# A change to a kernel

A Trainium2 kernel in raw Bass. Each change is traced through the code before it is run; then its result is given, and at the end why.

## The inputs

From the reference program:

~~~python
kernel_name = 'mk_decoder_postln_d1_seqx_r4_14c534'
~~~

The reference program's inputs, by name, type and shape:

~~~text
x: float32 [4, 512, 256]
ctx_1024: float32 [4, 512, 256]
L0_attn_Wq: float32 [256, 128]
L0_attn_Wk: float32 [256, 128]
L0_attn_Wg1: float32 [256, 16]
L0_attn_Wg2: float32 [16, 128]
L0_attn_Wv: float32 [256, 256]
L0_attn_Wg: float32 [256, 256]
L0_attn_bg: float32 [256]
L0_attn_Wo: float32 [256, 256]
L0_xattn_W_q: float32 [256, 256]
L0_xattn_W_k: float32 [256, 256]
L0_xattn_W_v: float32 [256, 256]
L0_xattn_W_o: float32 [256, 256]
L0_xattn_b_o: float32 [256]
L0_ffn_W_r: float32 [256, 256]
L0_ffn_W_k: float32 [256, 256]
L0_ffn_W_v: float32 [256, 256]
L0_ffn_mu_r: float32 [256]
L0_ffn_mu_k: float32 [256]
~~~

## The kernel

This version passes the check below. Parts that the changes do not touch are left out, as marked.

~~~python
from contextlib import ExitStack
import concourse.bass as bass
from concourse import mybir
ALU = mybir.AluOpType
ACT = mybir.ActivationFunctionType
F32 = mybir.dt.float32
BF16 = mybir.dt.bfloat16
AX = mybir.AxisListType
P = 128
B, S, D = 4, 512, 256
H = 16
DK, DV = 8, 16
HD = 16
ND = D // P
NT = S // P
NG = H // 4
EPS = 1e-5
LAG = 5
SLOTS_K = [0, 0, 1, 1, 0, 2]
SLOTS_Q = [0, 1, 0, 1, 2, 0]
VQ = 4
VE = DV // VQ
# ... lines 23 to 28 stand in the diff
SIDE_USES = {
    (0, 0): ("V0", "b", 2), (0, 1): ("V1", "b", 1),
    (1, 0): ("gv0", "r", 0), (1, 1): ("gv1", "r", 2), (1, 2): ("mean", "o", 1), (1, 3): ("gg1", "r", 0),
    (2, 0): ("y0", "f", 2), (2, 1): ("y1", "f", 1), (2, 2): ("var", "o", 0), (2, 3): ("gg", "r", 2),
    (3, 0): ("gq", "r", 1), (3, 1): ("gk", "r", 0), (3, 2): ("K0", "o", 2), (3, 3): ("K1", "o", 1),
    (4, 0): ("t0", "f", 0), (4, 1): ("t1", "f", 2), (4, 2): ("gy0", "o", 1), (4, 3): ("gy1", "o", 0),
    (5, 3): ("r0", "f", 1), (6, 0): ("gt0", "o", 0), (6, 1): ("gt1", "o", 2), (6, 2): ("r1", "f", 1),
    (7, 0): ("Q0", "o", 2), (7, 1): ("Q1", "o", 0), (8, 1): ("f0", "f", 0), (8, 3): ("f1", "f", 1),
    (11, 3): ("w0", "f", 1), (12, 3): ("w1", "f", 1),
# ... lines 38 to 45 left out
    return 7 if s < 0 else 0
MAXIMA = {}
for _which, _slot, _quarters, _heads in (("b", 0, 10 * NT, range(LAG, H)), ("o", 10, 5 * NT, range(LAG))):
    _tiles = [(_h, _i) for _h in _heads for _i in range(NT)]
    for _q in range(_quarters):
        MAXIMA[_slot + _q // NT, _q % NT] = [(_which, *_tile) for _tile in _tiles[
# ... lines 52 to 57 stand in the diff
        if batch is None:
            return
        uses[bank] = uses.get(bank, 0) + 1
        if name not in ("o0", "o1"):
            signals[bank] = signals.get(bank, 0) + 1
        at[name, batch] = (bank, uses[bank], signals.get(bank, 0))
    for s in STEPS:
        stage = dict(zip("robfe", stages(s)))
        r = stage["r"]
        for n in range(H):
            for i in range(NT):
                slot = n - scan_slot(s)
                if (slot, i) in ((1, 1), (5, 1)):
                    use(f"o{slot // 4}", stage["r"], scan_bank(s, "o"))
                if r is not None and n == gate_slot(r) and i % 2 == 1:
                    use(f"gz{i // 2}", r, 1)
                if r is not None and (n, i) == decay_slot(s):
# ... lines 75 to 81 stand in the diff
                    which, g = ROWS[n, i]
                    use(f"mr{g}", stage[which], 3)
# ... lines 84 to 89 stand in the diff
FIRST = 1
def count(per, b, n):
    return b * per + (n + FIRST)
def build(nc, t):
    ctx = ExitStack()
    with ctx:
# ... lines 96 to 98 left out
        def sem(name):
            counting.append(ctx.enter_context(nc.semaphore(name)))
            return counting[-1]
        banks = [ctx.enter_context(nc.psum_tensor(f"bank{i}", [P, 512], F32)) for i in range(8)]
        full = [sem(f"bank{i}_full") for i in range(8)]
        free = [sem(f"bank{i}_free") for i in range(8)]
# ... lines 105 to 108 left out
        wv = sb("wv", [P, ND, D])
        wg = sb("wg", [P, ND, D])
        bg = sb("bg", [P, ND])
        wo = sb("wo", [P, ND, D])
        xwq = sb("xwq", [P, ND, D])
        xwk = sb("xwk", [P, ND, D])
        xwv = sb("xwv", [P, ND, D])
        xwo = sb("xwo", [P, NG, D])
        xbo = sb("xbo", [P, D])
        fwr = sb("fwr", [P, ND, D])
        fwk = sb("fwk", [P, ND, D])
        fwv = sb("fwv", [P, ND, D])
        mur = sb("mur", [P, ND])
        muk = sb("muk", [P, ND])
        hsel = sb("hsel", [P, 2, 32])
        mavg = sb("mavg", [P, P])
        ident = sb("ident", [P, P])
        identb = sb("identb", [P, P], BF16)
        eps = sb("eps", [P, 1])
        one = sb("one", [P, 1])
# ... lines 129 to 145 left out
        x1 = sb("x1", [P, NT, D])
        x1b = sb("x1b", [P, 2, NT, D])
        x1T = sb("x1T", [P, ND, S])
# ... lines 149 to 158 left out
        PT = sb("PT", [P, 2, NT, S])
        den = sb("den", [P, S])
        OT = sb("OT", [P, NG, S])
        x2 = sb("x2", [P, NT, D])
        x2T = sb("x2T", [P, ND, S + 1])
        xr = sb("xr", [P, ND, S])
        xk = sb("xk", [P, ND, S])
        ka = sb("ka", [P, ND, S])
# ... lines 167 to 172 stand in the diff
        w_in = ctx.enter_context(nc.semaphore("w_in"))
        w2_in = ctx.enter_context(nc.semaphore("w2_in"))
        cst = ctx.enter_context(nc.semaphore("cst"))
        ks_set = ctx.enter_context(nc.semaphore("ks_set"))
        xT_in = sem("xT_in"); xt_in = sem("xt_in"); cT_in = sem("cT_in")
        v_32 = sem("v_32"); v_out = sem("v_out"); u_dve = sem("u_dve"); u_pool = sem("u_pool")
        v_in = [sem(f"v_in{q}") for q in range(VQ)]
        kz_abs = sem("kz_abs"); kz_exp = sem("kz_exp"); kz_ln = sem("kz_ln")
        kz_ls = sem("kz_ls");
        z_abs = sem("z_abs"); z_exp = sem("z_exp"); z_ln = sem("z_ln"); z_ls = sem("z_ls"); z_sig = sem("z_sig")
        gate_z = sem("gate_z")
        s_done = sem("s_done"); p_done = sem("p_done"); r_done = sem("r_done")
        o_sq = sem("o_sq"); o_rs = sem("o_rs"); o_gate = sem("o_gate"); gated = sem("gated")
        st_done = [sem(f"st{n}_done") for n in range(3)]
        mv_done = [sem(f"mv{n}_done") for n in range(3)]
        ve_done = [sem(f"ve{n}_done") for n in range(3)]
        rs_done = [sem(f"rs{n}_done") for n in range(3)]
        x1_done = sem("x1_done"); x1b_done = sem("x1b_done")
        K_hi = sem("K_hi"); K_r1 = sem("K_r1"); K_mid = sem("K_mid"); K_lo = sem("K_lo"); K_out = sem("K_out")
        Q_hi = sem("Q_hi"); Q_r1 = sem("Q_r1"); Q_mid = sem("Q_mid"); Q_lo = sem("Q_lo"); Q_out = sem("Q_out")
        K_in = [sem(f"K_in{g}") for g in range(NG)]
        Q_in = [sem(f"Q_in{g}") for g in range(NG)]
        m_step = sem("m_step"); m_parts = sem("m_parts"); m_in = sem("m_in")
        pv_done = sem("pv_done"); d_sh = sem("d_sh"); d_ln = sem("d_ln"); d_inv = sem("d_inv"); normal = sem("normal")
# ... lines 197 to 202 stand in the diff
                  (fwr, "fwr"), (fwk, "fwk"), (fwv, "fwv")]
        W_ALL = 16 * len(loads)
        W2_ALL = 16 * (len(loads2) + 1)
        CST = 8
        out_v = t["out"].rearrange("b (t p) d -> b p t d", p=P)
        xtok_v = t["x"].rearrange("b (t p) d -> b p t d", p=P)
        def full_of(name, b):
            bank, _, signal = USES.get((name, b), (0, 0, 0))
            return full[bank], signal + FIRST
        def free_for(name, b):
            bank, use, _ = USES[name, b]
            return free[bank], use - 1 + FIRST
        def read(name, b):
            bank, use, _ = USES[name, b]
            return free[bank], use + FIRST
        def bank_of(name, b):
            return BANK[name] if b is None else USES[name, b][0]
        def filled(name, b=None):
            return full[bank_of(name, b)]
        def emptied(name, b=None):
            return free[bank_of(name, b)]
        def bank(name, b=None):
            return banks[bank_of(name, b)]
        def tokens(name):
            return bank(name)[:, :].rearrange("p (t n) -> p t n", t=2)
        def product_of(r, e):
            if r == 0:
                return u_dve, e + 1 + FIRST
            made = DV // 2 * (r - 1) + e // 2 + 1
            return (u_dve, DV + made + FIRST) if e % 2 else (u_pool, made + FIRST)
        def values_in(queue, r, q):
# ... lines 234 to 239 stand in the diff
            sp.dma_start(xT[:, :, :], t["xT"][0]).then_inc(xT_in, 16)
            for dst, name in loads:
                sp.dma_start(dst[tuple(slice(None) for _ in dst.shape)], t[name]).then_inc(w_in, 16)
            for s in counting:
                sp.sem_inc(s, FIRST)
            sp.dma_start(cT[:, :, :], t["cT"][0]).then_inc(cT_in, 16)
            for dst, name in loads2:
                sp.dma_start(dst[tuple(slice(None) for _ in dst.shape)], t[name]).then_inc(w2_in, 16)
            sp.dma_start(xbo[:, :], t["xbo"][None, :].broadcast_to([P, D])).then_inc(w2_in, 16)
            sp.dma_start(xtok[:, :, :], xtok_v[0]).then_inc(xt_in, 16)
            def keys_in(b, g):
                sp.wait_ge(ks_set, 3)
                sp.wait_ge(K_out, count(48, b, 48))
                sp.wait_ge(*full_of(f"s{4 * g + 3}.2", b - 1))
                sp.wait_ge(*full_of(f"s{4 * g + 3}.3", b - 1))
                for s, part in enumerate(SLOTS_K):
                    heads = t["k_parts"][b, part, g // 2].rearrange("(h d) n -> d h n", d=HD)
                    sp.dma_start(KS[HD * s:HD * s + HD, 4 * g:4 * g + 4, :],
                                 heads[:, 4 * (g % 2):4 * (g % 2) + 4, :]).then_inc(K_in[g], 16)
            def queries_in(b, g):
                sp.wait_ge(Q_out, count(48, b, 48))
                sp.wait_ge(*full_of(f"s{4 * g + 3}.2", b - 1))
                sp.wait_ge(*full_of(f"s{4 * g + 3}.3", b - 1))
                for s, part in enumerate(SLOTS_Q):
                    heads = t["q_parts"][b, part, g // 2].rearrange("(h d) n -> d h n", d=HD)
                    sp.dma_start(QS[HD * s:HD * s + HD, 4 * g:4 * g + 4, :],
                                 heads[:, 4 * (g % 2):4 * (g % 2) + 4, :]).then_inc(Q_in[g], 16)
            for s in STEPS:
                r, o, b, f, e = stages(s)
                if b is not None:
                    keys_in(b, NG - 1)
                    queries_in(b, NG - 1)
# ... lines 272 to 278 stand in the diff
                    sp.wait_ge(v_32, count(ND, r, ND))
                    sp.dma_start(t["v_rows"][r].rearrange("t p n -> p t n"), full32[:, :, :]).then_inc(v_out, 16)
                    sp.wait_ge(v_out, count(16, r, 16))
                    if r > 0:
                        sp.wait_ge(*product_of(r - 1, DV - 2))
                        sp.wait_ge(*product_of(r - 1, DV - 1))
                    for q in range(2):
                        values_in(sp, r, q)
                if o is not None:
                    for p, part in enumerate((K_hi, K_mid, K_lo)):
                        sp.wait_ge(part, count(1, o, 1))
                        sp.dma_start(t["k_parts"][o, p].rearrange("t p n -> p t n"), parts[:, p, :, :]).then_inc(K_out, 16)
                    keys_in(o, 0)
                    if o + 1 < B:
                        sp.wait_ge(x1_done, count(NT, o, NT))
                        sp.dma_start(xtok[:, :, :], xtok_v[o + 1]).then_inc(xt_in, 16)
                if o is not None:
                    keys_in(o, 1)
                    for p, part in enumerate((Q_hi, Q_mid, Q_lo)):
                        sp.wait_ge(part, count(1, o, 1))
                        sp.dma_start(t["q_parts"][o, p].rearrange("t p n -> p t n"), parts[:, p, :, :]).then_inc(Q_out, 16)
                    queries_in(o, 0)
                    queries_in(o, 1)
                if r is not None and r + 1 < B:
                    sp.wait_ge(*full_of("gz1", r))
                    sp.dma_start(xT[:, :, :], t["xT"][r + 1]).then_inc(xT_in, 16)
# ... lines 305 to 311 stand in the diff
        @block.tensor
        def _(pe):
            pe.wait_ge(w_in, W_ALL)
            pe.wait_ge(cst, CST)
            def project(out, w_of, x_of):
                for k in range(ND):
                    ins = pe.matmul(out, w_of(k), x_of(k), start=(k == 0), stop=(k == ND - 1))
                return ins
            def by_feature(name, b, w, m, x):
                pe.wait_ge(*free_for(name, b))
                project(bank(name)[:, :], lambda k: w[:, k, m * P:(m + 1) * P], lambda k: x[:, k, :]).then_inc(filled(name), 1)
            def by_token(name, b, x, w, m, tiles=ND):
                pe.wait_ge(*free_for(name, b))
                for half in range(2):
                    tt = 2 * m + half
                    for k in range(tiles):
                        ins = pe.matmul(bank(name)[:, half * D:(half + 1) * D], x[:, k, tt * P:(tt + 1) * P],
                                        w[:, k, :], start=(k == 0), stop=(k == tiles - 1))
                ins.then_inc(filled(name), 1)
            def turn(name, b, x, m):
                pe.wait_ge(*free_for(name, b))
                for tt in range(NT):
                    ins = pe.transpose(bank(name)[:, tt * P:(tt + 1) * P], x[:, tt, m * P:(m + 1) * P], ident[:, :])
                ins.then_inc(filled(name), 1)
            def reduce_step(a, e):
                g, j, i = e // 8, (e % 8) // 2, e % 2
                pe.wait_ge(p_done, count(DV, a, e + 1))
                if e % 8 == 0:
                    pe.wait_ge(*free_for(f"o{g}", a))
# ... lines 341 to 363 left out
            def value_row(b, n):
# ... lines 365 to 372 left out
                for j in range(4):
                    ins = pe.matmul(bank(f"pv{g}")[32 * j:32 * j + 32, :], Vs[:, kt, 4 * g + j, :], PT[:, n % 2, j, :],
# ... lines 375 to 399 left out
            def gated_end(o, at, slot):
# ... lines 401 to 427 left out
                if at == (7, 0):
                    pe.wait_ge(*read("gt0", o))
                    pe.wait_ge(*read("gt1", o))
                    by_feature("Q0", o, xwq, 0, x1T)
                if at == (7, 1):
                    by_feature("Q1", o, xwq, 1, x1T)
            def feed_forward(f, at):
                if at == (2, 0):
                    pe.wait_ge(normal, count(NG, f, NG))
                    by_token("y0", f, OT, xwo, 0, NG)
                if at == (2, 1):
                    by_token("y1", f, OT, xwo, 1, NG)
                if at == (4, 0):
                    pe.wait_ge(x2_done, count(NT, f, NT))
                    turn("t0", f, x2, 0)
                if at == (4, 1):
                    turn("t1", f, x2, 1)
                if at == (5, 3):
                    pe.wait_ge(mix_done, count(2, f, 1))
                    by_token("r0", f, xr, fwr, 0)
                if at == (6, 2):
                    by_token("r1", f, xr, fwr, 1)
                if at == (8, 1):
                    pe.wait_ge(mix_done, count(2, f, 2))
                    by_feature("f0", f, fwk, 0, xk)
                if at == (8, 3):
                    by_feature("f1", f, fwk, 1, xk)
                if at == (11, 3):
                    pe.wait_ge(ka2, count(2, f, 2))
# ... lines 457 to 462 stand in the diff
                for n in range(H):
                    for i in range(NT):
                        if b is not None:
                            score_tile(b, n, i)
                        if r is not None:
# ... lines 468 to 475 stand in the diff
                            if stage[which] is not None:
                                max_tile(stage[which], h, tile)
                        if (n, i) in ROWS and stage[ROWS[n, i][0]] is not None:
                            max_rows(stage[ROWS[n, i][0]], ROWS[n, i][1])
                        if i == 1 and n >= 1 and b is not None:
# ... lines 481 to 486 stand in the diff
            act.wait_ge(w_in, W_ALL)
            act.wait_ge(cst, CST)
            def projecting(r, at, slot, decay_at):
                if at in ((1, 2), (1, 3)):
                    m = at[1] - 2
                    act.wait_ge(*full_of(f"gv{m}", r))
                    if m == 0:
                        act.wait_ge(Q_lo, count(1, r - 2, 1) if r >= 2 else FIRST)
                    act.activation(full32[:, m, :], bank(f"gv{m}")[:, :], ACT.Copy).then_inc(emptied(f"gv{m}"), 1)
                    act.wait_ge(*read(f"gv{m}", r))
                    act.sem_inc(v_32, 1)
                if at == (2, 0):
                    act.wait_ge(*full_of("gg1", r))
                    act.activation(kg1[:, :], bank("gg1")[0:16, :], ACT.Copy).then_inc(emptied("gg1"), 1)
                if at == (3, 1):
                    act.wait_ge(*full_of("gg", r))
                    act.activation(kz[:, 0, :], bank("gg")[:, :], ACT.Copy).then_inc(emptied("gg"), 1)
                if at == (3, 2):
                    act.wait_ge(*full_of("gq", r))
                    act.wait_ge(p_done, count(DV, r, 0))
                    act.activation(qT[:, :], bank("gq")[:, :], ACT.Copy).then_inc(emptied("gq"), 1)
                if at == (3, 3):
                    act.wait_ge(*full_of("gk", r))
                    act.wait_ge(s_done, count(DV, r, 0))
                    act.activation(kT[:, :], bank("gk")[:, :], ACT.Copy, scale=float(DK) ** -0.5).then_inc(emptied("gk"), 1)
                if at == (3, 3):
                    act.wait_ge(*read("gg", r))
                    act.wait_ge(s_done, count(DV, r, 0))
                    act.activation(ab[:, 0, :], kz[:, 0, :], ACT.Abs).then_inc(kz_abs, 1)
                if at == (4, 0):
                    act.wait_ge(kz_abs, count(1, r, 1))
                    act.activation(ab[:, 0, :], ab[:, 0, :], ACT.Exp, scale=-1.0).then_inc(kz_exp, 1)
# ... lines 519 to 525 left out
                if at in ((gate_slot(r), 2), (gate_slot(r) + 1, 1)):
# ... lines 527 to 529 left out
                    act.activation(kz[:, 1 + m, :], bank(f"gz{m}")[:, :], ACT.Identity,
                                   bias=bg[:, m:m + 1]).then_inc(emptied(f"gz{m}"), 1)
# ... lines 532 to 551 left out
            def gated_end(o, at):
# ... lines 553 to 584 left out
                if at == (7, 2):
                    for m in range(ND):
                        act.wait_ge(*full_of(f"Q{m}", o))
                        act.wait_ge(K_lo, count(1, o, 1))
                        act.activation(full32[:, m, :], bank(f"Q{m}")[:, :], ACT.Copy,
                                       scale=float(HD) ** -0.5).then_inc(emptied(f"Q{m}"), 1)
# ... lines 591 to 597 left out
            def feed_forward(f, at):
# ... lines 599 to 615 left out
                if at == (9, 2):
                    act.wait_ge(r_exp, count(1, f, 1))
                    act.activation(ra[:, :, :], ra[:, :, :], ACT.Ln, bias=one[:, :]).then_inc(r_ln, 1)
                if at in ((8, 3), (9, 1)):
                    m = at[0] - 8
                    act.wait_ge(*full_of(f"f{m}", f))
                    act.wait_ge(*full_of("w1", f - 1))
                    act.activation(ka[:, m, :], bank(f"f{m}")[:, :], ACT.Relu).then_inc(emptied(f"f{m}"), 1)
                    act.wait_ge(*read(f"f{m}", f))
                    act.activation(ka[:, m, :], ka[:, m, :], ACT.Square).then_inc(ka2, 1)
                if at == (10, 3):
                    act.wait_ge(r_ls, count(1, f, 1))
                    act.activation(ra[:, :, :], ra[:, :, :], ACT.Exp).then_inc(r_sig, 1)
            def max_rows(b, g):
                act.wait_ge(*full_of(f"mr{g}", b))
                act.wait_ge(m_in, count(16 * NG, b, 16 * g))
                act.activation(mrow[:, :], bank(f"mr{g}")[0:48, 0:P // 2].bitcast(BF16), ACT.Copy).then_inc(emptied(f"mr{g}"), 1)
                act.wait_ge(*read(f"mr{g}", b))
                act.dma_start(QS[NS:NR, 4 * g:4 * g + 4, :], mrow[:, :]).then_inc(m_in, 16)
            def exp_tile(b, n, j):
                name = f"s{n}.{j}"
                act.wait_ge(*full_of(name, b))
                if j == 0:
                    act.wait_ge(pv_done, FIRST + max(H * b + n - 1, 0))
                act.activation(PT[:, n % 2, j, :], bank(name)[:, :], ACT.Exp).then_inc(emptied(name), 1)
            def unload(b, g):
                act.wait_ge(pv_done, count(H, b, 4 * (g + 1)))
                act.wait_ge(*full_of("y1", b - 1))
                act.activation(OT[:, g, :], bank(f"pv{g}")[:, :], ACT.Copy).then_inc(emptied(f"pv{g}"), 1)
            def invert(b, g):
                act.wait_ge(d_sh, count(NG, b, g + 1))
# ... lines 647 to 652 stand in the diff
                for n in range(H):
                    group = ((f, NG - 1) if n == 1 else (b, n // 4 - 1)) if n % 4 == 1 else (None, None)
                    for i in range(NT):
                        if i == 0 and group[0] is not None:
# ... lines 657 to 663 stand in the diff
                        if b is not None:
                            exp_tile(b, n, i)
                        if (n, i) in ROWS and stage[ROWS[n, i][0]] is not None:
                            max_rows(stage[ROWS[n, i][0]], ROWS[n, i][1])
                        if i == 2 and group[0] is not None:
                            invert(*group)
                        if n == 0 and i == 3 and b is not None:
                            for m in range(2):
                                act.wait_ge(*full_of(f"V{m}", b))
                                act.wait_ge(pv_done, count(H, b, 0))
# ... lines 674 to 679 stand in the diff
            dve.memset(eps4[:, :], EPS).then_inc(cst, 1)
            dve.memset(zero[:, :], 0.0).then_inc(cst, 1)
            dve.memset(MP[:, :, :], 0.0).then_inc(cst, 1)
            dve.memset(one[:, :], 1.0).then_inc(cst, 1)
            dve.memset(x2T[:, :, 0:1], 0.0).then_inc(cst, 1)
            dve.wait_ge(w_in, W_ALL)
            dve.tensor_copy(identb[:, :], ident[:, :]).then_inc(cst, 1)
# ... lines 687 to 690 left out
            def first_rest(hi, r1, b):
                dve.wait_ge(hi, count(1, b, 1))
                dve.tensor_tensor(full32[:, :, :], full32[:, :, :], parts[:, 0, :, :], ALU.subtract).then_inc(r1, 1)
            def second_rest(mid, lo, b):
                dve.wait_ge(mid, count(1, b, 1))
                dve.tensor_tensor(parts[:, 2, :, :], full32[:, :, :], parts[:, 1, :, :], ALU.subtract).then_inc(lo, 1)
            def statistics(n, src, b):
                for tt in range(NT):
                    ins = dve.bn_stats(st[n][:, tt, :], src[:, tt, :])
                ins.then_inc(st_done[n], 1)
                dve.wait_ge(st_done[n], count(1, b, 1))
                for tt in range(NT):
                    ins = dve.bn_aggr(mv[n][:, tt, :], st[n][:, tt, :])
                ins.then_inc(mv_done[n], 1)
            def norm(n, src, dst, done, b):
                dve.wait_ge(rs_done[n], count(1, b, 1))
                for tt in range(NT):
                    dve.tensor_scalar(dst[:, tt, :], src[:, tt, :], mv[n][:, tt, 0:1], rs[n][:, tt:tt + 1],
                                      ALU.subtract, ALU.mult).then_inc(done, 1)
# ... lines 710 to 737 left out
            def gated_end(o, at):
# ... lines 739 to 748 left out
                if at == (2, 0):
                    dve.wait_ge(*full_of("mean", o))
                    for g in range(ND):
                        ins = dve.tensor_tensor(oS[:, g, :], oS[:, g, :], bank("mean")[:, :], ALU.subtract)
# ... lines 753 to 767 left out
            def feed_forward(f, at):
                xb = x1b[:, f % 2, :, :]
# ... lines 770 to 789 left out
                if at in ((5, 1), (6, 1)):
                    mu, dst = ((mur, xr), (muk, xk))[at[0] - 5]
                    dve.wait_ge(mix_p, count(1, f, 1))
                    dve.wait_ge(*full_of("r1", f - 1))
                    for m in range(ND):
                        ins = dve.scalar_tensor_tensor(dst[:, m, :], xk[:, m, :], mu[:, m:m + 1], x2T[:, m, 0:S],
                                                       ALU.mult, ALU.add)
                    ins.then_inc(mix_done, 1)
                if at == (10, 1):
                    dve.wait_ge(r_ln, count(1, f, 1))
                    dve.scalar_tensor_tensor(ra[:, :, :], rl[:, :, :], 0.0, ra[:, :, :], ALU.min, ALU.subtract)\
                       .then_inc(r_ls, 1)
                if at in ((12, 1), (13, 1)):
                    m = at[0] - 12
                    dve.wait_ge(r_sig, count(1, f, 1))
                    dve.wait_ge(*full_of(f"w{m}", f))
                    dve.tensor_tensor(ra[:, 2 * m:2 * m + 2, :], tokens(f"w{m}"),
                                      ra[:, 2 * m:2 * m + 2, :], ALU.mult).then_inc(emptied(f"w{m}"), 1)
            def last_norm(e, at):
                if at == (0, 2):
                    dve.wait_ge(*read("w1", e))
                    dve.tensor_tensor(ra[:, :, :], ra[:, :, :], x2[:, :, :], ALU.add).then_inc(f_mul, 1)
                if at == (0, 3):
                    dve.wait_ge(f_mul, count(1, e, 1))
                    statistics(2, ra, e)
                if at == (1, 2):
                    norm(2, ra, y3, x3_done, e)
            def max_tile(b, h, i):
                n = f"m{h}.{i}"
                dve.wait_ge(*full_of(n, b))
                if h % 4 == 0 and i == 0:
                    dve.wait_ge(m_parts, count(NG, b - 1, h // 4 + 1) if b else FIRST)
                dve.tensor_reduce(MX[:, NT * h + i:NT * h + i + 1], bank(n)[:, :], AX.X, ALU.max).then_inc(emptied(n), 1)
            def spread(b, g):
                dve.wait_ge(*read(f"pv{g}", b))
                dve.wait_ge(normal, count(NG, b, g))
                dve.stream_shuffle(den[:, :], OT[:, g, :], [HD] * 32).then_inc(d_sh, 1)
# ... lines 827 to 841 stand in the diff
                        if r is not None:
                            projecting(r, (n, i), n - scan_slot(s))
                        for which, h, tile in MAXIMA.get((n, i), []):
                            if stage[which] is not None:
                                max_tile(stage[which], h, tile)
                        if group[0] is not None and i == 1:
# ... lines 848 to 853 stand in the diff
            pool.wait_ge(w_in, W_ALL)
            pool.wait_ge(cst, CST)
            def second_rest(mid, lo, b):
                pool.wait_ge(mid, count(1, b, 1))
                pool.tensor_tensor(parts[:, 2, :, :], full32[:, :, :], parts[:, 1, :, :], ALU.subtract).then_inc(lo, 1)
            def inverse_deviation(n, b):
                pool.wait_ge(mv_done[n], count(1, b, 1))
                pool.tensor_tensor(rs[n][:, :], mv[n][:, :, 1], eps4[:, :], ALU.add).then_inc(ve_done[n], 1)
                pool.wait_ge(ve_done[n], count(1, b, 1))
                pool.tensor_tensor(rs[n][:, :], rs[n][:, :], mhalf[:, :], ALU.pow).then_inc(rs_done[n], 1)
            def projecting(r, at, slot):
                i = at[1]
                if r > 0 and 0 <= slot < DV // 2 and i == 0:
                    e = 2 * slot
                    pool.wait_ge(v_in[e // VE], count(16, r, 16))
                    if e == 0:
                        pool.wait_ge(*read("gk", r))
                        pool.wait_ge(*full_of("var", r - 1))
                    if e >= 2:
                        pool.wait_ge(s_done, count(DV, r, e - 1))
                    pool.tensor_tensor(U[:, e % 2, :], kT[:, :], VB[:, e % VR, :], ALU.mult).then_inc(u_pool, 1)
                done = 2 * slot + i // 2 - 1
                if i % 2 == 1 and 0 <= done < DV - 1:
                    multiply(r, done)
                if (slot, i) == (DV // 2 - 1, NT - 1):
                    multiply(r, DV - 1)
            def multiply(r, e):
                pool.wait_ge(s_done, count(DV, r, e + 1))
                if e == 0:
                    pool.wait_ge(*read("gq", r))
                pool.wait_ge(r_done, count(DV, r, max(e - 1, 0)))
                pool.tensor_tensor(Pq[:, e % 2, :], qT[:, :], St[:, e % 2, :], ALU.mult).then_inc(p_done, 1)
            def gated_end(o, at):
# ... lines 887 to 893 left out
                if at == (3, 1):
                    pool.wait_ge(o_rs, count(1, o, 1))
                    pool.wait_ge(o_gate, count(1, o, 1))
                    pool.tensor_tensor(oS[:, :, :], oS[:, :, :], rsd.unsqueeze(1).broadcast_to([P, ND, S]),
                                       ALU.mult).then_inc(gated, 1)
# ... lines 899 to 902 left out
                if at == (6, 3):
                    pool.wait_ge(w2_in, W2_ALL)
                    pool.wait_ge(x1_done, count(NT, o, NT))
                    pool.wait_ge(x2_done, count(NT, o - 1, 0) if o else FIRST)
                    pool.tensor_tensor(x1b[:, o % 2, :, :], x1[:, :, :], xbo[:, :].unsqueeze(1).broadcast_to([P, NT, D]),
                                       ALU.add).then_inc(x1b_done, 1)
# ... lines 909 to 911 left out
            def max_parts(b, g):
                pool.wait_ge(*read(f"m{4 * g + 3}.{NT - 2}", b))
                pool.wait_ge(*read(f"m{4 * g + 3}.{NT - 1}", b))
                pool.wait_ge(*full_of(f"mr{(g - 1) % NG}", b if g else b - 1))
                m = MX[:, 16 * g:16 * g + 16]
                ops = [lambda: pool.tensor_tensor(MP[:, 0, :], m, zero[:, :], ALU.add),
                       lambda: pool.tensor_tensor(MR[:, 0, :], m, MP[:, 0, :], ALU.subtract),
                       lambda: pool.tensor_tensor(MP[:, 1, :], MR[:, 0, :], zero[:, :], ALU.add)]
                for k, op in enumerate(ops):
                    op().then_inc(m_step, 1)
                    pool.wait_ge(m_step, count(3 * NG, b, 3 * g + k + 1))
                pool.tensor_tensor(MP[:, 2, :], MR[:, 0, :], MP[:, 1, :], ALU.subtract).then_inc(m_parts, 1)
            for s in STEPS:
                r, o, b, f, e = stages(s)
                stage = {"r": r, "o": o, "b": b, "f": f, "e": e}
                for n in range(H):
# ... lines 928 to 936 stand in the diff
                        if r is not None:
                            projecting(r, (n, i), n - scan_slot(s))
def layouts(i):
    import numpy as np
    def rows(w):
        return np.ascontiguousarray(w.reshape(-1, P, w.shape[1]).transpose(1, 0, 2))
    def by_feature(x):
        return np.ascontiguousarray(x.transpose(0, 2, 1).reshape(B, ND, P, S).transpose(0, 2, 1, 3))
    eh = np.arange(D).reshape(H, DV).T.reshape(-1)
    xwo = np.zeros((NG, 4, 32, D), np.float32)
    xwo[:, :, :HD] = i["L0_xattn_W_o"].reshape(NG, 4, HD, D)
# ... lines 948 to 953 left out
    return {
# ... lines 955 to 960 left out
        "xwo": np.ascontiguousarray(xwo.reshape(NG, P, D).transpose(1, 0, 2)), "xbo": i["L0_xattn_b_o"],
        "fwr": rows(i["L0_ffn_W_r"].T), "fwk": rows(i["L0_ffn_W_k"].T), "fwv": rows(i["L0_ffn_W_v"].T),
        "mur": np.ascontiguousarray(i["L0_ffn_mu_r"].reshape(ND, P).T),
        "muk": np.ascontiguousarray(i["L0_ffn_mu_k"].reshape(ND, P).T),
        "hsel": hsel, "mavg": mavg,
        "ident": np.eye(P, dtype=np.float32),
# ... lines 967 to 983 left out
~~~

## The check

Each version is built for the chip and then run in the instruction-level simulator with its race detector on. The run must end, and the outputs must be finite and agree with the reference within bounds. A version can fail by a data race, a semaphore race, a deadlock, NaN or inf, wrong values, a read of memory that it has not written, or a refusal by the build. The simulator fills memory that was never written with NaN and refuses most reads of bytes that still belong to an earlier tile.

## Change 1, to the kernel above

~~~diff
--- before.py
+++ after.py
@@ -23,6 +23,7 @@
 VR = 2 * VE
 NS = 16 * len(SLOTS_K)
 NR = NS + 3
+LAST = B - 1
 STEPS = range(-2, B + 2)
 def stages(s):
     return [x if 0 <= x < B else None for x in (s + 2, s + 1, s, s - 1, s - 2)]
@@ -52,6 +53,9 @@
             _q * len(_tiles) // _quarters:(_q + 1) * len(_tiles) // _quarters]]
 PARTS = {(2, 3): ("b", 1), (6, 2): ("b", 2), (10, 1): ("b", 3), (14, 0): ("o", 0)}
 ROWS = {(3, 2): ("b", 1), (6, 3): ("b", 2), (10, 3): ("b", 3), (14, 3): ("o", 0)}
+TAIL = [("ty0", 0), ("ty1", 2), ("ty2", 3), ("ty3", 4), ("tt0", 1), ("tt1", 5), ("tr0", 6), ("tf0", 0),
+        ("tr1", 2), ("tf1", 3), ("tw0", 4), ("tw1", 1)]
+FIRST_SUMS = {(14, 2): 0, (14, 3): 1, (15, 0): 2, (15, 2): 3}
 def number_uses():
     uses, signals, at = {}, {}, {}
     def use(name, batch, bank):
@@ -75,7 +79,8 @@
                     use("decay", r, 5 if s < 0 else 2)
                 if (n, i) in SIDE_USES:
                     name, which, bank = SIDE_USES[n, i]
-                    use(name, stage[which], bank)
+                    if (which, stage[which]) != ("f", LAST):
+                        use(name, stage[which], bank)
                 for which, h, tile in MAXIMA.get((n, i), []):
                     use(f"m{h}.{tile}", stage[which], 3 + tile % 2)
                 if (n, i) in ROWS:
@@ -84,6 +89,8 @@
                 use(f"s{n}.{i}", stage["b"], 5 + i % 2)
                 if n % 4 == 1 and i == 0:
                     use(f"pv{n // 4}", stage["b"], 7)
+    for name, bank in TAIL:
+        use(name, LAST, bank)
     return at
 USES = number_uses()
 BANK = {name: use[0] for (name, _), use in USES.items()}
@@ -167,6 +174,7 @@
         rl = sb("rl", [P, NT, D])
         ra = xr[:, :, :].rearrange("p a (t n) -> p (a t) n", n=D)
         y3 = rl
+        za = x1T[:, :, :].rearrange("p a (t n) -> p (a t) n", n=D)
         st = [sb(f"st{n}", [P, NT, 6]) for n in range(3)]
         mv = [sb(f"mv{n}", [P, NT, 2]) for n in range(3)]
         rs = [sb(f"rs{n}", [P, NT]) for n in range(3)]
@@ -197,6 +205,7 @@
         x2_done = sem("x2_done"); mix_p = sem("mix_p"); mix_done = sem("mix_done")
         r_abs = sem("r_abs"); r_exp = sem("r_exp"); r_ln = sem("r_ln"); r_ls = sem("r_ls"); r_sig = sem("r_sig")
         ka2 = sem("ka2"); f_mul = sem("f_mul"); x3_done = sem("x3_done"); o_out = sem("o_out")
+        l_ln = sem("l_ln"); l_rs = sem("l_rs"); l_x2T = sem("l_x2T")
         loads = [(wv, "wv"), (wg1, "wg1"), (wg2, "wg2"), (wq, "wq"), (wk, "wk"), (wg, "wg"),
                  (bg, "bg"), (ident, "ident"), (mur, "mur"), (muk, "muk"), (hsel, "hsel"), (mavg, "mavg")]
         loads2 = [(xwk, "xwk"), (wo, "wo"), (xwq, "xwq"), (xwv, "xwv"), (xwo, "xwo"),
@@ -234,6 +243,8 @@
             heads = t["v_rows"][r].rearrange("t (h q e) n -> q (t h) (e n)", q=VQ, e=VE)
             at = VE * (q % 2)
             queue.dma_start(VB[:, at:at + VE, :], heads[q].unsqueeze(1).broadcast_to([H, DK, VE * S])).then_inc(v_in[q], 16)
+        def halves(name):
+            return bank(name)[:, :].rearrange("p (m n) -> p m n", m=2)
         block = ctx.enter_context(nc.Block())
         @block.sync
         def _(sp):
@@ -272,7 +283,7 @@
                 if o is not None and b is not None:
                     sp.wait_ge(*full_of("V1", b))
                     sp.dma_start(cT[:, :, :], t["cT"][o]).then_inc(cT_in, 16)
-                if e is not None:
+                if e is not None and e < LAST:
                     sp.wait_ge(x3_done, count(NT, e, NT))
                     sp.dma_start(out_v[e], y3[:, :, :]).then_inc(o_out, 16)
                 if r is not None:
@@ -305,7 +316,10 @@
                 if o is not None:
                     keys_in(o, 2)
                     queries_in(o, 2)
-            sp.wait_ge(o_out, 16 * B + FIRST)
+            for h in range(2):
+                sp.wait_ge(x3_done, count(NT, LAST, 2 * h + 2))
+                sp.dma_start(out_v[LAST][:, 2 * h:2 * h + 2, :], y3[:, 2 * h:2 * h + 2, :]).then_inc(o_out, 16)
+            sp.wait_ge(o_out, 16 * (B + 1) + FIRST)
             sp.wait_ge(v_out, 16 * B + FIRST)
             sp.wait_ge(K_out, 48 * B + FIRST)
             sp.wait_ge(Q_out, 48 * B + FIRST)
@@ -457,6 +471,46 @@
                     by_token("w0", f, ka, fwv, 0)
                 if at == (12, 3):
                     by_token("w1", f, ka, fwv, 1)
+            def first_sums(tile):
+                name = f"ty{tile}"
+                pe.wait_ge(*free_for(name, LAST))
+                pe.wait_ge(normal, count(NG, LAST, NG - 1))
+                for k in range(NG - 1):
+                    pe.matmul(bank(name)[:, 0:D], OT[:, k, tile * P:(tile + 1) * P], xwo[:, k, :],
+                              start=(k == 0), stop=False)
+            def tail():
+                def turn_half(h):
+                    pe.wait_ge(x2_done, count(NT, LAST, 2 * h + 2))
+                    pe.wait_ge(*free_for(f"tt{h}", LAST))
+                    for m in range(ND):
+                        for tt in range(2):
+                            at = m * D + tt * P
+                            ins = pe.transpose(bank(f"tt{h}")[:, at:at + P], x2[:, 2 * h + tt, m * P:(m + 1) * P], ident[:, :])
+                    ins.then_inc(filled(f"tt{h}"), 1)
+                def mixed_half(h):
+                    pe.wait_ge(mix_done, count(2, LAST, 2 * h + 1))
+                    by_token(f"tr{h}", LAST, xr, fwr, h)
+                    pe.wait_ge(mix_done, count(2, LAST, 2 * h + 2))
+                    pe.wait_ge(*free_for(f"tf{h}", LAST))
+                    for m in range(ND):
+                        for k in range(ND):
+                            ins = pe.matmul(halves(f"tf{h}")[:, m, :], fwk[:, k, m * P:(m + 1) * P],
+                                            xk[:, k, h * D:(h + 1) * D], start=(k == 0), stop=(k == ND - 1))
+                    ins.then_inc(filled(f"tf{h}"), 1)
+                def out_half(h):
+                    pe.wait_ge(ka2, count(2, LAST, h + 1))
+                    by_token(f"tw{h}", LAST, ka, fwv, h)
+                pe.wait_ge(normal, count(NG, LAST, NG))
+                for tile in range(NT):
+                    name = f"ty{tile}"
+                    pe.matmul(bank(name)[:, 0:D], OT[:, NG - 1, tile * P:(tile + 1) * P], xwo[:, NG - 1, :],
+                              start=False, stop=True).then_inc(filled(name), 1)
+                turn_half(0)
+                turn_half(1)
+                mixed_half(0)
+                mixed_half(1)
+                out_half(0)
+                out_half(1)
             for s in STEPS:
                 r, o, b, f, e = stages(s)
                 stage = {"r": r, "o": o, "b": b, "f": f, "e": e}
@@ -468,8 +522,10 @@
                             projecting(r, (n, i), n - scan_slot(s))
                         if o is not None:
                             gated_end(o, (n, i), n + H - scan_slot(s - 1))
-                        if f is not None:
+                        if f is not None and f < LAST:
                             feed_forward(f, (n, i))
+                        if b == LAST and (n, i) in FIRST_SUMS:
+                            first_sums(FIRST_SUMS[n, i])
                         if b is not None and n == 0 and i < 2:
                             by_token(f"V{i}", b, cT, xwv, i)
                         for which, h, tile in MAXIMA.get((n, i), []):
@@ -481,6 +537,7 @@
                             value_row(b, n - 1)
                         if i == 1 and n == 0 and f is not None:
                             value_row(f, H - 1)
+            tail()
         @block.scalar
         def _(act):
             act.preload_act_table_set("natural_log_exp_and_others")
@@ -647,6 +704,48 @@
                 act.activation(den[:, :], den[:, :], ACT.Ln).then_inc(d_ln, 1)
                 act.wait_ge(d_ln, count(NG, b, g + 1))
                 act.activation(den[:, :], den[:, :], ACT.Exp, scale=-1.0).then_inc(d_inv, 1)
+            def tail():
+                def inverse_deviation_half(n, h, k):
+                    act.wait_ge(mv_done[n], count(1, LAST, h + 1))
+                    act.activation(rs[n][:, 2 * h:2 * h + 2], mv[n][:, 2 * h:2 * h + 2, 1], ACT.Ln,
+                                   bias=eps[:, :]).then_inc(l_ln, 1)
+                    act.wait_ge(l_ln, FIRST + k)
+                    act.activation(rs[n][:, 2 * h:2 * h + 2], rs[n][:, 2 * h:2 * h + 2], ACT.Exp, scale=-0.5).then_inc(l_rs, 1)
+                def turned(h):
+                    act.wait_ge(*full_of(f"tt{h}", LAST))
+                    act.wait_ge(mix_done, count(2, LAST, 0))
+                    act.activation(x2T[:, :, 1 + h * D:1 + (h + 1) * D], halves(f"tt{h}"), ACT.Copy).then_inc(l_x2T, 1)
+                def squared(h):
+                    act.wait_ge(*full_of(f"tf{h}", LAST))
+                    act.wait_ge(*full_of("w1", LAST - 1))
+                    act.activation(ka[:, :, h * D:(h + 1) * D], halves(f"tf{h}"), ACT.Relu).then_inc(emptied(f"tf{h}"), 1)
+                    act.wait_ge(*read(f"tf{h}", LAST))
+                    act.activation(ka[:, :, h * D:(h + 1) * D], ka[:, :, h * D:(h + 1) * D], ACT.Square).then_inc(ka2, 1)
+                def soft_half(h):
+                    z = za[:, 2 * h:2 * h + 2, :]
+                    act.wait_ge(*full_of(f"tr{h}", LAST))
+                    act.wait_ge(*full_of("Q1", LAST))
+                    act.activation(z, halves(f"tr{h}"), ACT.Abs).then_inc(r_abs, 1)
+                    act.wait_ge(r_abs, count(1, LAST, h + 1))
+                    act.activation(z, z, ACT.Exp, scale=-1.0).then_inc(r_exp, 1)
+                    act.wait_ge(r_exp, count(1, LAST, h + 1))
+                    act.activation(z, z, ACT.Ln, bias=one[:, :]).then_inc(r_ln, 1)
+                def sigmoid_half(h):
+                    z = za[:, 2 * h:2 * h + 2, :]
+                    act.wait_ge(r_ls, count(1, LAST, h + 1))
+                    act.activation(z, z, ACT.Exp).then_inc(r_sig, 1)
+                inverse_deviation_half(1, 0, 1)
+                turned(0)
+                inverse_deviation_half(1, 1, 2)
+                turned(1)
+                soft_half(0)
+                squared(0)
+                sigmoid_half(0)
+                soft_half(1)
+                squared(1)
+                sigmoid_half(1)
+                inverse_deviation_half(2, 0, 3)
+                inverse_deviation_half(2, 1, 4)
             for s in STEPS:
                 r, o, b, f, e = stages(s)
                 stage = {"r": r, "o": o, "b": b, "f": f, "e": e}
@@ -657,7 +756,7 @@
                             unload(*group)
                         if r is not None:
                             projecting(r, (n, i), n - scan_slot(s), decay_slot(s))
-                        if f is not None:
+                        if f is not None and f < LAST:
                             feed_forward(f, (n, i))
                         if o is not None:
                             gated_end(o, (n, i))
@@ -674,6 +773,7 @@
                                 act.activation(Vs[:, 2 * m:2 * m + 2, :, 0:HD],
                                                bank(f"V{m}")[:, :].rearrange("p (t h e) -> p t h e", t=2, e=HD),
                                                ACT.Copy).then_inc(emptied(f"V{m}"), 1)
+            tail()
         @block.vector
         def _(dve):
             dve.memset(eps[:, :], EPS).then_inc(cst, 1)
@@ -827,15 +927,88 @@
             def normalise(b, g):
                 dve.wait_ge(d_inv, count(NG, b, g + 1))
                 dve.tensor_tensor(OT[:, g, :], OT[:, g, :], den[:, :], ALU.mult).then_inc(normal, 1)
+            def tail():
+                xb = x1b[:, LAST % 2, :, :]
+                def add_half(h):
+                    for tile in (2 * h, 2 * h + 1):
+                        dve.wait_ge(*full_of(f"ty{tile}", LAST))
+                        dve.wait_ge(x1b_done, count(1, LAST, 1))
+                        dve.tensor_tensor(xb[:, tile, :], bank(f"ty{tile}")[:, 0:D], xb[:, tile, :], ALU.add)\
+                           .then_inc(emptied(f"ty{tile}"), 1)
+                def statistics_half(n, src, h):
+                    for tt in (2 * h, 2 * h + 1):
+                        ins = dve.bn_stats(st[n][:, tt, :], src[:, tt, :])
+                    ins.then_inc(st_done[n], 1)
+                    dve.wait_ge(st_done[n], count(1, LAST, h + 1))
+                    for tt in (2 * h, 2 * h + 1):
+                        ins = dve.bn_aggr(mv[n][:, tt, :], st[n][:, tt, :])
+                    ins.then_inc(mv_done[n], 1)
+                def norm_half(n, src, dst, done, h, k):
+                    dve.wait_ge(l_rs, FIRST + k)
+                    dve.wait_ge(mv_done[n], count(1, LAST, h + 1))
+                    for tt in (2 * h, 2 * h + 1):
+                        dve.tensor_scalar(dst[:, tt, :], src[:, tt, :], mv[n][:, tt, 0:1], rs[n][:, tt:tt + 1],
+                                          ALU.subtract, ALU.mult).then_inc(done, 1)
+                def difference_half(h):
+                    at = h * D
+                    dve.wait_ge(l_x2T, FIRST + h + 1)
+                    dve.wait_ge(*full_of("f1", LAST - 1))
+                    dve.tensor_tensor(xk[:, :, at:at + D], x2T[:, :, at + 1:at + 1 + D], x2T[:, :, at:at + D], ALU.subtract)\
+                       .then_inc(mix_p, 1)
+                def mix_half(mu, dst, h):
+                    at = h * D
+                    dve.wait_ge(mix_p, count(1, LAST, h + 1))
+                    dve.wait_ge(*full_of("r1", LAST - 1))
+                    for m in range(ND):
+                        ins = dve.scalar_tensor_tensor(dst[:, m, at:at + D], xk[:, m, at:at + D], mu[:, m:m + 1],
+                                                       x2T[:, m, at:at + D], ALU.mult, ALU.add)
+                    ins.then_inc(mix_done, 1)
+                def soft_half(h):
+                    z = za[:, 2 * h:2 * h + 2, :]
+                    dve.wait_ge(r_ln, count(1, LAST, h + 1))
+                    dve.scalar_tensor_tensor(z, halves(f"tr{h}"), 0.0, z, ALU.min, ALU.subtract).then_inc(r_ls, 1)
+                def result_half(h):
+                    z = za[:, 2 * h:2 * h + 2, :]
+                    dve.wait_ge(r_sig, count(1, LAST, h + 1))
+                    dve.wait_ge(*full_of(f"tw{h}", LAST))
+                    dve.tensor_tensor(z, halves(f"tw{h}"), z, ALU.mult).then_inc(emptied(f"tw{h}"), 1)
+                    dve.wait_ge(*read(f"tw{h}", LAST))
+                    dve.tensor_tensor(z, z, x2[:, 2 * h:2 * h + 2, :], ALU.add).then_inc(f_mul, 1)
+                    dve.wait_ge(f_mul, count(1, LAST, h + 1))
+                    statistics_half(2, za, h)
+                add_half(0)
+                dve.wait_ge(*read("ty0", LAST))
+                dve.wait_ge(*read("ty1", LAST))
+                statistics_half(1, xb, 0)
+                add_half(1)
+                dve.wait_ge(x3_done, count(NT, LAST, 0))
+                norm_half(1, xb, x2, x2_done, 0, 1)
+                dve.wait_ge(*read("ty2", LAST))
+                dve.wait_ge(*read("ty3", LAST))
+                statistics_half(1, xb, 1)
+                difference_half(0)
+                norm_half(1, xb, x2, x2_done, 1, 2)
+                mix_half(mur, xr, 0)
+                mix_half(muk, xk, 0)
+                difference_half(1)
+                mix_half(mur, xr, 1)
+                mix_half(muk, xk, 1)
+                soft_half(0)
+                soft_half(1)
+                result_half(0)
+                result_half(1)
+                dve.wait_ge(o_out, count(16, LAST, 0))
+                norm_half(2, za, y3, x3_done, 0, 3)
+                norm_half(2, za, y3, x3_done, 1, 4)
             for s in STEPS:
                 r, o, b, f, e = stages(s)
                 stage = {"r": r, "o": o, "b": b, "f": f, "e": e}
                 for n in range(H):
                     group = ((f, NG - 1) if n == 1 else (b, n // 4 - 1)) if n % 4 == 1 else (None, None)
                     for i in range(NT):
-                        if e is not None:
+                        if e is not None and e < LAST:
                             last_norm(e, (n, i))
-                        if f is not None:
+                        if f is not None and f < LAST:
                             feed_forward(f, (n, i))
                         if o is not None:
                             gated_end(o, (n, i))
@@ -848,6 +1021,7 @@
                             spread(*group)
                         if group[0] is not None and i == 3:
                             normalise(*group)
+            tail()
         @block.gpsimd
         def _(pool):
             pool.memset(mhalf[:, :], -0.5).then_inc(cst, 1)
@@ -928,9 +1102,9 @@
                     for i in range(NT):
                         if (n, i) in PARTS and stage[PARTS[n, i][0]] is not None:
                             max_parts(stage[PARTS[n, i][0]], PARTS[n, i][1])
-                        if e is not None and (n, i) == (1, 0):
+                        if e is not None and e < LAST and (n, i) == (1, 0):
                             inverse_deviation(2, e)
-                        if f is not None:
+                        if f is not None and f < LAST:
                             feed_forward(f, (n, i))
                         if o is not None:
                             gated_end(o, (n, i))
~~~

### Trace

1. Hunks in order.
 - `LAST = 3`.
 - `TAIL` lists twelve uses: ty0 bank 0, ty1 bank 2, ty2 bank 3, ty3 bank 4, tt0 bank 1, tt1 bank 5, tr0 bank 6, tf0 bank 0, tr1 bank 2, tf1 bank 3, tw0 bank 4, tw1 bank 1. `FIRST_SUMS` places the four early sums.
 - `number_uses` drops side uses of ("f", 3) and appends `TAIL`.
 - `za` aliases `x1T`.
 - New semaphores `l_ln`, `l_rs`, `l_x2T`; helper `halves`.
 - SP: last output in two halves, final `o_out` wait raised to 16*5+1.
 - PE: `first_sums`, `tail`, and `feed_forward` skipped for batch 3.
 - ACT: `tail` with half-size deviation, turn, square and softplus parts.
 - DVE: `tail` with add, statistics, norm, mix and result halves.
 - Pool: `inverse_deviation(2, e)` and `feed_forward` skipped for batch 3.

2. Numbering. `STEPS` is -2..5. In step 3, b=3, f=2, e=1, and r and o are None. In step 4, f=3, e=2. In step 5, e=3. Could a tail use come in program order before a numbered ordinary use of its bank? `first_sums` runs in step 3 at (14,2)..(15,3) on banks 0, 2, 3, 4. The "b" maxima use banks 3 and 4 in slots 0..9, "b" rows use bank 3 no later than (10,3), and f=2 side uses end at (12,3). Entries of "o" and "r" are None there. The order agrees.

3. Early sums. `pe.wait_ge(normal, count(NG, LAST, NG - 1))` asks for 12+3+1=16. `normalise(3, 2)` runs on DVE at n=13, i=3, before PE reaches (14,2). Three matmuls with start only at k=0 leave the group open. The tail adds k=3 with `start=False, stop=True` and increments full once. Since each group has its own bank with no other matmul between, the has_written bits survive, as the Trainium skill describes for one group per bank. These sums are sound.

4. Add and first norm. DVE `add_half(0)` waits ty0 and ty1, reads `x1b_done` at 3+1+1, writes `xb` tiles 0 and 1, and increments `emptied` for banks 0 and 2. The `read` waits precede `bn_stats`. `mv_done[1]` rises to 3+1+1=5 for half 0 and 6 for half 1; ACT waits exactly those. `l_rs` is 2, 3, 4, 5 for k=1..4 in ACT order, matching DVE's `FIRST + k`. x2 is overwritten only after `x3_done` at 12+1, whose increments follow the e=2 work that read x2.

5. Is there a cycle between DVE and ACT in the first part? ACT: deviation 0, `turned(0)`, deviation 1, `turned(1)`. DVE: add0, stats0, add1, norm0, stats1, difference0, norm1. `turned(0)` needs tt0, which needs x2_done at 12+2+1 from norm0. difference0 needs `l_x2T` 2 from `turned(0)`. norm1 needs `l_rs` 3, produced after `turned(0)` with stats1 already issued. No cycle here.

6. Shift edges. `turned(0)` writes x2T columns 1..256, and difference0 reads 1..256 and 0..255. `turned(1)` writes 257..512 and difference1 reads 256..512. Column 0 comes from the `memset` of `x2T[:, :, 0:1]`. The halves do not collide.

7. Mix. xr half 0 is formed from xk half 0, then xk half 0 in place, on one DVE queue; `mix_done` goes 7+1, 7+2 in count form (6+1+1, 6+2+1). That count is misstated: with 2 per batch and batch 3 the values are 8 and 9, then halves of h=1 give 10 and 11. PE's `2 * h + 1` and `2 * h + 2` ask for 8, 9, 10, 11. Agreed.

8. `za`. The last readers of x1T are the Q projections of batch 3; ACT waits `full_of("Q1", LAST)` before writing. Shapes are [P,2,256] on both sides. DVE's softplus reads one PSUM tensor and one SBUF tensor, which is legal. The aliasing closes with that wait.

9. Now free counts per bank. `free_for` returns `use - 1 + FIRST`, so each use must be followed by one `emptied` increment if its bank is used again. Later uses in `TAIL`: tf0 after ty0 (bank 0), tr1 after ty1 (bank 2), tf1 after ty2 (bank 3), tw0 after ty3 (bank 4), tw1 after tt0 (bank 1). Each ty is released by `.then_inc(emptied(f"ty{tile}"), 1)` in `add_half`, so the first four are met.

10. Bank 1: who releases tt0? Its only reader is `turned(0)`: `act.activation(x2T[...], halves(f"tt{h}"), ACT.Copy).then_inc(l_x2T, 1)`. It increments `l_x2T` alone. The following lines of ACT's tail release only `tf{h}`; DVE's tail releases `ty` and `tw`. No line names `emptied("tt0")`.

11. Numbers. Let bank 1 have N ordinary uses before the tail. tt0 is use N+1 and waits free[1] >= N+1 (N releases plus FIRST). tw1 is use N+2 and `by_token("tw1", ...)` waits free[1] >= N+1+FIRST = N+2. With one release per ordinary use, free[1] stops at N+1. Could a spare increment exist? The printed bank-1 releases are one per use (gq, V1, f1, gz, w0, w1); some others stand in omitted lines, and the waits fit one per use. The dropped f uses of batch 3 are skipped in both the numbering and the engines, so no surplus arises there.

12. Consequence. PE finishes `out_half(0)` and stops in `out_half(1)` at `free_for("tw1", 3)`. DVE's `result_half(1)` waits `full_of("tw1", LAST)`; the only release of bank 1 left is tw1's own, after that. DVE never reaches `norm_half(2, ...)`, `x3_done` stays at 13, and SP waits for 15.

13. Remaining places. tt1 (bank 5), tr0 (bank 6) and tr1 (bank 2) also lack releases but have no successor on their banks. `ka` is split by column, and tw0 reads only columns 0..255 while `squared(1)` writes the rest. Output total is three whole DMAs plus two halves, 80+1, which matches. ACT's half-size operands are ordinary SBUF or PSUM patterns. No race was found before the stall.

14. Forecast: the missing release of tt0 meets every schedule, since it is a count and not a timing. The run is expected to reach the last output half and then stop, with PE, DVE, ACT and SP waiting for ever.

Verdict before the run: it deadlocks (chance of passing: 4 in 100).

### Result

The version deadlocked.

~~~text
DeadlockException: Deadlock detected!
simulate(): machine quiescent with 29 timeline(s) still parked — deadlock:
  core 0 I-2827: parked on SemWait { wait: SyncWait { sync_type: semaphore, id: 109, ant_name: Some("bank1_free"), wait_mode: sem_ge_imm, wait_value: Some(48), wait_reg: None }, receive_overhead_ns: 29 }
  core 0 I-4148: parked on SemWait { wait: SyncWait { sync_type: semaphore, id: 153, ant_name: Some("mv2_done"), wait_mode: sem_ge_imm, wait_value: Some(6), wait_reg: None }, receive_overhead_ns: 8 }
  core 0 I-5497: parked on SemWait { wait: SyncWait { sync_type: semaphore, id: 101, ant_name: Some("bank1_full"), wait_mode: sem_ge_imm, wait_value: Some(49), wait_reg: None }, receive_overhead_ns: 7 }
[cut]
~~~

## Trying a fix

Steps 10 to 12 found it: `turned(0)` never releases tt0. `bank1_free` at 48 is PE's wait for tw1, `bank1_full` at 49 DVE's, `mv2_done` at 6 ACT's; the message is cut there. A repair must release after tt0's read; `l_x2T` still follows.

~~~diff
--- before.py
+++ after.py
@@ -715,5 +715,7 @@
                     act.wait_ge(*full_of(f"tt{h}", LAST))
                     act.wait_ge(mix_done, count(2, LAST, 0))
-                    act.activation(x2T[:, :, 1 + h * D:1 + (h + 1) * D], halves(f"tt{h}"), ACT.Copy).then_inc(l_x2T, 1)
+                    act.activation(x2T[:, :, 1 + h * D:1 + (h + 1) * D], halves(f"tt{h}"), ACT.Copy).then_inc(emptied(f"tt{h}"), 1)
+                    act.wait_ge(*read(f"tt{h}", LAST))
+                    act.sem_inc(l_x2T, 1)
                 def squared(h):
                     act.wait_ge(*full_of(f"tf{h}", LAST))
~~~

The copy now raises bank 1's count to 48, so PE can issue tw1. ACT waits for that same completion before raising `l_x2T`, as it does for `v_32`, so DVE still sees finished columns. Bank 5 gains one release with no later user. tr0 and tr1 need none. The main risk is a race that the stall hid in the last output half; the printed counts there agree. Chance of passing: 90 in 100.

The patched version passed the check.

The run confirms that the release of tt0 ends the stall and that the check finds no second fault behind it; the patched version was not run on a chip. The patch cures the fault. ACT now waits for each turned copy to complete before its next instruction. The release could also have been raised from DVE's `difference_half`, after its `l_x2T` wait. The bank 5 release was not tested alone.

## Why change 1 failed

The deciding rule is in the code: `free_for` returns `use - 1 + FIRST`, so a later use of a bank waits for one increment of its free semaphore per earlier use, whatever other semaphore the reader raises. Before the change batch 3 took the ordinary path, whose printed readers end in `emptied(...)`. A chip would hang too: the Trainium skill, under "Debugging Trainium Hangs", names unsatisfiable semaphore waits as a usual cause.

The trace in hindsight. The forecast was right, by the true cause. Steps 10 and 11 decided it. Step 2 is false in "(14,2)..(15,3)": the last entry of `FIRST_SUMS` is `(15, 2)`; the order of uses it finds is not affected. Step 3 is false in "before PE reaches (14,2)": engine streams are independent, and the order comes from `pe.wait_ge(normal, count(NG, LAST, NG - 1))`, value 16. Step 7 is false in "That count is misstated": 7+1 and 7+2 are 8 and 9, right as first written. Step 11 rested partly on left-out releases; the stall at that wait settles that no spare increment exists. Step 8 calls the Q projections x1T's last readers while part of `gated_end` is left out. The patched version leaves the `za` alias unchanged and passes.

To carry over. When a change adds uses to a counted bank-release scheme, check for every use with a successor on its bank that one increment of that bank's free semaphore follows its last read, by the reader or by an instruction ordered after it. An increment of a private semaphore does not count.
